# A change to a kernel

A Trainium2 kernel in raw Bass. Each change is traced through the code before it is run; then its result is given, and at the end why.

## The inputs

From the reference program:

~~~python
kernel_name = 'mk_cond_seq_d2_seqx_r4_9d95fd'
~~~

The reference program's inputs, by name, type and shape:

~~~text
x: float32 [8, 512, 256]
cond_1024: float32 [8, 256]
mask_BxS_bf1: bool [8, 512]
mask_BxS_bk0: bool [8, 512]
L0_cond_torus_dist: float32 [1, 512, 512]
L0_cond_ln1_g: float32 [256]
L0_cond_ln1_b: float32 [256]
L0_cond_Wqkv: float32 [256, 768]
L0_cond_Wout: float32 [256, 256]
L0_cond_torus_scale: float32 [16]
L0_cond_ln2_g: float32 [256]
L0_cond_ln2_b: float32 [256]
L0_cond_W1: float32 [256, 1024]
L0_cond_b1: float32 [1024]
L0_cond_W2: float32 [1024, 256]
L0_cond_b2: float32 [256]
L0_cond_Wt: float32 [256, 512]
L0_cond_bt: float32 [512]
L1_cond_qkv_w: float32 [256, 768]
L1_cond_proj_w: float32 [256, 256]
L1_cond_proj_b: float32 [256]
L1_cond_fc1_w: float32 [256, 1024]
L1_cond_fc1_b: float32 [1024]
L1_cond_fc2_w: float32 [1024, 256]
L1_cond_fc2_b: float32 [256]
L1_cond_ada1_w: float32 [256, 256]
L1_cond_ada1_b: float32 [256]
L1_cond_ada2_w: float32 [256, 1536]
L1_cond_ada2_b: float32 [1536]
~~~

## The kernel

This version passes the check below. Parts that the changes do not touch are left out, as marked.

~~~python
from contextlib import ExitStack
import concourse.bass as bass
from concourse import mybir
ALU = mybir.AluOpType
ACT = mybir.ActivationFunctionType
F32 = mybir.dt.float32
F32R = mybir.dt.float32r
U8 = mybir.dt.uint8
I32 = mybir.dt.int32
P = 128
EPS = 1e-5
PAD = 1e30
QUERY_SCALE = (-0.25, 0.25)
def build(nc, d, out):
    B, L, D = d["x"].shape
    H = d["L0_cond_torus_scale"].shape[0]
    F = d["L0_cond_W1"].shape[1]
    HD = D // H
    TT = L // P
    DC = D // P
    FCH = F // P
    HG = 4
    G = H // HG
    SLOT = P // HG
    TERMS = ((0, 0), (0, 1), (1, 0))
    HROWS = len(TERMS) * HD
    MASK_AT = 2 * HROWS
    KROWS = MASK_AT + 1
    UNITS = 2 * H
    HALF = L // 2
    GQ = 2 * G
    TILES = 2 * UNITS
    RING = 6
    EARLY = L - P
    PEAK_AT = KROWS
    ALL_ROWS = KROWS + 4
    ROWS_LOADED = (4 * len(TERMS) + 1) * 16
    N = 2 * B
    DENSE = 3
    assert HD == 16 and TT == 4 and DC == 2 and G == 4 and FCH == 8
    FIRST = {0: [("v", 0)], 1: [("v", 1)], 2: [("t3", 0), ("t3", 1)], 4: [("v", 2)], 5: [("v", 3), ("t1", 0)],
             6: [("t1", 1)], 7: [("wout", 0)], 8: [("wout", 1)], 9: [("wout", 2)], 10: [("wout", 3)],
             11: [("qk", 0)], 12: [("qk", 1)], 13: [("qk", 2)], 14: [("qk", 3)], 15: [("t2", 0), ("t2", 1)],
             17: [("up", 0), ("up", 1), ("up", 2), ("up", 3)], 21: [("up", 4), ("up", 5), ("up", 6), ("up", 7)],
# ... lines 45 to 50 left out
    HEADS = {0: [("v", 3), ("t3", 0), ("t3", 1)], 1: [("t1", 0), ("t1", 1)], 2: [("wout", 0), ("wout", 1)],
             3: [("wout", 2), ("wout", 3), ("qk", 0)], 5: [("qk", 1)],
             6: [("qk", 2)], 7: [("t2", 0), ("t2", 1)], 8: [("qk", 3)],
             10: [("up", 0), ("up", 1), ("up", 2), ("up", 3)], 13: [("up", 4), ("up", 5), ("up", 6), ("up", 7)],
# ... lines 55 to 58 left out
    ANY = {0: [("v", 0), ("v", 1)], 1: [("t3", 0), ("t3", 1)], 2: [("v", 2), ("v", 3)], 3: [("t1", 0), ("t1", 1)],
           4: [("wout", 0)], 5: [("wout", 1)], 6: [("wout", 2)], 7: [("wout", 3)], 9: [("qk", 0)],
           11: [("qk", 1)], 12: [("qk", 2)], 13: [("qk", 3)], 14: [("t2", 0), ("t2", 1)],
           17: [("up", 0), ("up", 1)], 19: [("up", 2), ("up", 3)], 21: [("up", 4), ("up", 5)],
           23: [("up", 6), ("up", 7)], 26: [("down", 0)], 28: [("down", 1)], 30: [("down", 2)], 32: [("down", 3)]}
# ... lines 64 to 71 left out
    BACK = ("t3", "wout", "t2", "up", "down")
# ... lines 73 to 80 left out
    for second in (HEADS, ANY):
# ... lines 82 to 85 left out
        PLACE.append({x: i for i, x in enumerate(order)})
# ... lines 87 to 91 left out
    with ExitStack() as ctx:
        def sb(name, shape, dt=F32):
            return ctx.enter_context(nc.sbuf_tensor(name, shape, dt))
        def ps(name):
            return ctx.enter_context(nc.psum_tensor(name, [P, L], F32))
# ... lines 97 to 100 left out
        x_mid = dram("x_mid", (B, L, D))
        qk_halves = dram("qk_halves", (N, 2, 2, D, L))
        mod_rows = dram("mod_rows", (B, 4 * D))
        flags = dram("flags", (1, 1), I32)
        score = ctx.enter_context(nc.psum_tensor("score", [P, 2, L], F32))
        score_bank = [score[:, i, :] for i in range(2)]
        pair_scores = score[:, :, :].rearrange("p a b -> p (a b)").rearrange("p (t a k) -> p t a k", t=TT, a=2)
        turned_bank = [ps(f"turned{i}") for i in range(2)]
        pv_bank = ps("pv")
        token_bank = pv_bank[:, HALF:L]
# ... lines 111 to 121 left out
        dist = sb("dist", [P, TT, L])
        ln1_gb = sb("ln1_gb", [P, 2, DC])
        ln2_gb = sb("ln2_gb", [P, 2, DC])
        ab = sb("ab", [P, 2, DC, B])
        shifted = sb("shifted", [P, 3, 2, L])
        def shifted_rows(i):
            return shifted[:, i, :, :].rearrange("p a (c n) -> p (a c) n", n=D)
        x_in_t = sb("x_in_t", [P, TT, D])
        x_res = sb("x_res", [P, TT, D])
        x_norm = sb("x_norm", [P, TT, D])
        branch = dist[:, 0:2, :].rearrange("p a (c n) -> p (a c) n", n=D)
        mod = dist[:, 2:4, :].rearrange("p a (c n) -> p (a c) n", n=D)
        res_rows = [shifted_rows(1), x_res[:, :, :]]
        mods = [shifted_rows(0), mod]
        branches = [branch, shifted_rows(2)]
        feat_a = sb("feat_a", [P, 2, DC, L], F32R)
# ... lines 138 to 144 stand in the diff
        no_bias = sb("no_bias", [P, L])
        probs = sb("probs", [P, RING, TT, HALF])
        head_probs = probs[:, :, 0:2, :].rearrange("p r a b -> p r (a b)")
        head_out = sb("head_out", [P, 2, HALF])
        all_out = head_out[:, :, :].rearrange("p a b -> p (a b)")
        inv_sum = sb("inv_sum", [P, TT, HG])
        attn = sb("attn", [P, TT, D])
        hidden = sb("hidden", [P, FCH, L])
        feat_tmp = hidden[:, FCH - DC:FCH, :]
        row_max = sb("row_max", [P, 2 * TT])
        split_peak = sb("split_peak", [P, 4 * TT], F32R)
        peaks = sb("peaks", [4 * TT, P], F32R)
        minus_mean = sb("minus_mean", [P, TT])
        norm_shift = sb("norm_shift", [P, TT])
        stats = sb("stats", [P, 2, TT, 6])
# ... lines 160 to 162 left out
        mask_row = sb("mask_row", [1, L], U8)
        mask_neg = sb("mask_neg", [1, L], F32R)
# ... lines 165 to 168 left out
        raw_qkv_2 = [rows[:, :, :].rearrange("p a b -> p (a b)")[:, 0:3 * D] for rows in (x_norm, attn)]
# ... lines 170 to 176 left out
        early_flag = sb("early_flag", [1, 1], I32)
        cond_t = sb("cond_t", [P, DC, B])
        cond_g = sb("cond_g", [P, DC, B])
        u_t = sb("u_t", [P, DC, B])
        tp = sb("tp", [P, 4, B])
        bt_col = sb("bt_col", [P, 4])
        ada1_col = sb("ada1_col", [P, DC])
        w_t = attn[:, :, :].rearrange("p a b -> p (a b)").rearrange("p (c n) -> p c n", c=DC)
        ada1 = x_res[:, 0:2, :]
        ada2 = hidden[:, 0:6, :].rearrange("p a b -> p (a b)").rearrange("p (c n) -> p c n", c=DC)
        ada = shifted[0:B, :, :, :].rearrange("p a b c -> p (a b c)")[:, 0:6 * D]
        mod_out = x_res[0:B, :, :].rearrange("p a b -> p (a b)")
        names = ("cond_loaded", "wqkv_loaded", "dist_loaded", "rest_loaded", "wout_loaded", "wup_loaded",
                 "down_loaded", "ada_loaded", "masks_loaded", "qkv_high", "out_high", "up_high",
                 "qkv_split", "out_split", "up_split", "pool_consts", "ones_set", "value_ones", "cond_ready", "tp_ready",
                 "ab_ready", "ab_step", "ada1_ready", "silu_ready", "ada_ready", "ada_step", "mod_ready",
                 "early_ready", "early_turned", "flag_step", "flag_ready", "mod_stored", "flag_stored",
                 "x_loaded", "res_loaded", "mask_loaded", "mask_ready", "col_loaded", "col_ready", "vmask_ready",
                 "mod_loaded", "halves_stored0", "halves_stored1", "base_free", "group0_loaded", "group1_loaded",
                 "scores_ready", "scores_used", "bias_ready", "act_bias_ready", "no_bias_set", "peak_ready",
                 "shifted_ready", "turned_ready", "probs_ready", "probs_used", "head_out_ready", "token_ready",
                 "inv_ready", "attn_ready", "dense_ready", "dense_used0", "dense_used1", "dense_used2",
                 "t1_high", "t2_high", "t3_high", "qk_high", "t1_low", "t2_low",
                 "stats_ready0", "stats_ready1", "mean_ready0", "mean_ready1", "var_ready0", "var_ready1",
                 "rstd_ready0", "rstd_ready1", "norm_ready0", "norm_ready1", "bias_added", "mid_ready",
                 "res_ready0", "res_ready1", "scaled", "y_ready", "y_stored", "scale_step", "row_ones", "peak_high",
                 "split_ready", "peak_turned", "peaks_ready", "peaks_loaded", "mean_minus", "norm_shift_ready", "normed",
                 "y_scaled", "y_done", "last_ready")
# ... lines 205 to 210 stand in the diff
            return mods[(m - B) % 2] if short(m) else mod
        def used(piece, n):
            return s[f"dense_used{place(piece, n) % DENSE}"]
        def bank_of(piece, n):
            return dense_bank[place(piece, n) % DENSE]
        def bank_free(eng, piece, n):
            if place(piece, n) >= DENSE:
                eng.wait_ge(s[f"dense_used{place(piece, n) % DENSE}"], place(piece, n) // DENSE)
        def piece_read(eng, piece, n):
            eng.wait_ge(s[f"dense_used{place(piece, n) % DENSE}"], place(piece, n) // DENSE + 1)
        def piece_ready(eng, piece, n):
            eng.wait_ge(s["dense_ready"], place(piece, n) + 1)
        def halves_ready(eng, name, n):
            if n < B and name != "t3":
                eng.wait_ge(s[name + "_low"], DC * n + DC)
            else:
                for c in range(DC):
                    piece_read(eng, (name, c), n)
        def run(eng, prologue, turn, epilogue):
# ... lines 230 to 232 left out
            eng.wait_ge(s["flag_stored"], 16)
            flag = eng.value_load(flags[0:1, 0:1], min_val=0, max_val=1)
            with eng.If(flag > 0):
# ... lines 236 to 240 left out
            with eng.Else():
# ... lines 242 to 246 left out
        def _(sp):
# ... lines 248 to 252 left out
            def x_free(m):
                if m < B:
                    sp.wait_ge(s["norm_ready0"], m + 1)
                else:
                    piece_ready(sp, ("t1", DC - 1), m)
            def load_res(m):
                src = d["x"][m] if m < B else x_mid[m - B]
                sp.dma_start(res_of(m), src.rearrange("(t p) n -> p t n", p=P)).then_inc(s["res_loaded"], 16)
            def load_mod(m):
                sp.dma_start(mod_of(m), mod_rows[m - B].rearrange("(a n) -> a n", n=D).unsqueeze(0)
                             .broadcast_to([P, 4, D])).then_inc(s["mod_loaded"], 16)
            def load_mask(m):
                rows = d["mask_BxS_bf1"] if m < B else d["mask_BxS_bk0"]
                sp.dma_start(mask_row[:, :], rows[m % B:m % B + 1, :]).then_inc(s["mask_loaded"], 16)
                if m >= B:
                    with nc.allow_non_contiguous_dma(reason="the mask laid on partitions"):
                        sp.dma_start(mask_col[:, :], rows[m - B].rearrange("(t p) -> p t", p=P))\
                            .then_inc(s["col_loaded"], 16)
            def store_half(m, c):
                piece_read(sp, ("qk", c), m)
                rows = slice(P * (c // 2), P * (c // 2) + P)
# ... lines 274 to 290 stand in the diff
                    for r, (x, y) in enumerate(TERMS):
                        at = slice(HROWS * a + HD * r, HROWS * a + HD * r + HD)
# ... lines 293 to 300 stand in the diff
            def next_mask(m):
                for i in range(2):
                    sp.wait_ge(s[f"group{i}_loaded"], 2 * ROWS_LOADED * m)
                if m > B:
                    sp.wait_ge(s["vmask_ready"], m - B)
                load_mask(m)
            def store_y(m):
                src = x_norm
                if not short(m):
                    sp.wait_ge(s["y_ready"], m + 1)
                elif m < N - 1:
                    sp.wait_ge(s["y_done"], m - B + 1)
                else:
                    sp.wait_ge(s["last_ready"], 1)
                    src = attn
                dst = x_mid[m] if m < B else out[m - B]
                sp.dma_start(dst.rearrange("(t p) n -> p t n", p=P), src[:, :, :]).then_inc(s["y_stored"], 16)
            def load(dst, src, loaded):
                sp.dma_start(dst, src).then_inc(s[loaded], 16)
            def load_down(pre, down, up_b, down_b):
                load(w_down[:, :, :], d[pre + down].rearrange("(c p) n -> p c n", p=P), "down_loaded")
                load(up_bias[:, :], d[pre + up_b].rearrange("(c p) -> p c", p=P), "down_loaded")
                load(down_bias[:, :], d[pre + down_b].unsqueeze(0).broadcast_to([P, D]), "down_loaded")
            def prologue():
                with nc.allow_non_contiguous_dma(reason="small vectors laid on partitions"):
# ... lines 326 to 334 left out
                    load(scale[:, :], d["L0_cond_torus_scale"].unsqueeze(0).broadcast_to([P, H]), "dist_loaded")
# ... lines 336 to 339 left out
                    load(ada, d["L1_cond_ada2_b"].unsqueeze(0).broadcast_to([B, 6 * D]), "ada_loaded")
# ... lines 341 to 343 left out
                    load(out_bias[:, :], d["L1_cond_proj_b"].unsqueeze(0).broadcast_to([P, D]), "rest_loaded")
                    load(raw_out[0], d["L0_cond_Wout"].rearrange("(c p) n -> p c n", p=P), "wout_loaded")
                    load(raw_up[0], d["L0_cond_W1"].rearrange("(c p) n -> p c n", p=P), "wup_loaded")
                    load_down("L0_cond_", "W2", "b1", "b2")
                x_free(0)
                load_x(1)
                store_half(0, 0)
                store_half(0, 1)
                sp.wait_ge(s["ones_set"], 2)
                load_group(0, 0)
                store_half(0, 2)
                store_half(0, 3)
                load_group(0, 1)
                sp.wait_ge(s["mod_ready"], 1)
                sp.dma_start(mod_rows, mod_out).then_inc(s["mod_stored"], 16)
                sp.wait_ge(s["flag_ready"], 1)
                sp.dma_start(flags, early_flag[:, :]).then_inc(s["flag_stored"], 16)
# ... lines 361 to 368 stand in the diff
                if n == B:
                    sp.wait_ge(s["y_ready"], B - 1)
                    load_res(B - 1)
# ... lines 372 to 383 stand in the diff
                    sp.wait_ge(s["turned_ready"], TILES * B)
                if n == B + 1:
# ... lines 386 to 393 stand in the diff
                    piece_read(sp, ("up", FCH - 2), B - 1)
                    piece_ready(sp, ("down", TT - 1), B - 1)
                    sp.wait_ge(s["bias_added"], TT * B)
# ... lines 397 to 405 stand in the diff
                    return
                if n - 2 >= B:
                    store_y(n - 2)
                if n > 0:
                    if n > 1:
                        sp.wait_ge(s["y_ready"], n - 1)
                    if n == 1:
                        sp.wait_ge(s["mod_stored"], 16)
                    load_res(n - 1)
                    if n - 1 >= B:
                        load_mod(n - 1)
                if n == B - 1:
                    sp.wait_ge(s["y_stored"], 16 * (n - 1))
                    load(raw_qkv_2[0], d["L1_cond_qkv_w"][0:P, :], "wqkv_loaded")
                    piece_ready(sp, ("t3", DC - 1), n - 1)
                    load(raw_qkv_2[1], d["L1_cond_qkv_w"][P:D, :], "wqkv_loaded")
                if n == B:
                    sp.wait_ge(s["scores_used"], TILES * B)
                    load(raw_out[1], d["L1_cond_proj_w"].rearrange("(c p) n -> p c n", p=P), "wout_loaded")
                    load(raw_up[1], d["L1_cond_fc1_w"].rearrange("(c p) n -> p c n", p=P), "wup_loaded")
                if n + 2 < N:
                    x_free(n + 1)
                    load_x(n + 2)
                load_group(n, 2)
                if n < B:
                    load_group(n, 3)
                    next_mask(n + 1)
                    for c in range(4):
                        store_half(n + 1, c)
                    load_group(n + 1, 0)
                    if n > 0:
                        store_y(n - 1)
                    load_group(n + 1, 1)
# ... lines 439 to 442 left out
                load_group(n, 3)
                if n + 1 < N:
                    next_mask(n + 1)
                if n + 1 < N:
                    load_group(n + 1, 0)
                    load_group(n + 1, 1)
                if n == B:
                    store_y(B - 1)
                    piece_read(sp, ("up", FCH - 1), B - 1)
                    piece_read(sp, ("up", FCH - 2), B - 1)
                    piece_ready(sp, ("down", TT - 1), B - 1)
# ... lines 454 to 456 left out
            def epilogue():
                store_y(N - 2)
                if not short(N - 1):
# ... lines 460 to 465 left out
        def _(pool):
# ... lines 467 to 473 left out
            def make_bias(n, u):
                h = HG * (u // 8) + u % 4
                half = u // 4 % 2
                if n > 0 or u > 1:
                    pool.wait_ge(s["scores_used"], TILES * n + 2 * u - 2)
                pool.tensor_scalar(bias[:, u % 2, :, :], dist[:, 2 * half:2 * half + 2, :], scale[:, h:h + 1], 0.0,
                                   ALU.mult, ALU.add).then_inc(s["bias_ready"], 1)
            def subtract_max(n, u):
                for i in range(2):
                    t = 2 * u + i
                    pool.wait_ge(s["scores_used"], TILES * n + t + 1)
# ... lines 485 to 487 left out
            def mask(m):
                pool.wait_ge(s["mask_loaded"], 16 * m + 16)
                pad = -PAD if m < B else PAD
                pool.tensor_scalar(mask_neg[:, :], mask_row[:, :], pad, -pad,
                                   ALU.mult, ALU.add).then_inc(s["mask_ready"], 1)
                pool.wait_ge(s["mask_ready"], m + 1)
            def value_mask(m):
# ... lines 495 to 498 left out
                pool.tensor_copy(v_ext[:, :, :, HD], mask_colf[:, :].unsqueeze(2).broadcast_to([P, TT, H]))\
# ... lines 500 to 503 left out
            def add_shift(m, i):
                if i == 0:
                    pool.wait_ge(s["res_loaded"], 16 * m + 16)
                    pool.wait_ge(s["mod_loaded"], 16 * (m - B) + 16)
                else:
                    piece_ready(pool, ("t2", DC - 1), m)
                pool.tensor_tensor(res_of(m)[:, :, :], res_of(m)[:, :, :],
                                   mod_of(m)[:, 2 * i + 1:2 * i + 2, :].broadcast_to([P, TT, D]), ALU.add)\
                    .then_inc(s[f"res_ready{i}"], 1)
                pool.wait_ge(s[f"res_ready{i}"], m - B + 1)
            def prologue():
# ... lines 515 to 522 left out
                pool.memset(q_rows[MASK_AT:ALL_ROWS, :, :, :].bitcast(F32), 1.0).then_inc(s["ones_set"], 1)
                pool.wait_ge(s["ones_set"], 1)
                pool.memset(k_rows[:, :, :, :, :].bitcast(F32), 0.0).then_inc(s["ones_set"], 1)
# ... lines 526 to 528 left out
            def back(m):
# ... lines 530 to 534 left out
                else:
                    add_shift(m, 0)
                    inverse_std(m, 0)
                    add_shift(m, 1)
# ... lines 539 to 541 left out
                pool.wait_ge(s["mean_minus"], m - B + 1)
                pool.tensor_tensor(norm_shift[:, :], minus_mean[:, :], rstd[:, 1, :], ALU.mult)\
                    .then_inc(s["norm_shift_ready"], 1)
                pool.wait_ge(s["norm_shift_ready"], m - B + 1)
            def finish_y(m):
                pool.wait_ge(s["normed"], m - B + 1)
                pool.tensor_tensor(x_norm[:, :, :], x_norm[:, :, :],
                                   mod_of(m)[:, 2:3, :].broadcast_to([P, TT, D]), ALU.mult).then_inc(s["y_scaled"], 1)
                pool.wait_ge(s["y_scaled"], m - B + 1)
                pool.tensor_tensor(x_norm[:, :, :], x_norm[:, :, :], res_of(m)[:, :, :], ALU.add)\
                    .then_inc(s["y_done"], 1)
                pool.wait_ge(s["y_done"], m - B + 1)
            def short_turn(n):
                if n == B:
                    back(n - 1)
# ... lines 557 to 565 stand in the diff
                if n > B:
                    inverse_std(n - 1, 1)
                    norm_offset(n - 1)
            def turn(n):
                if short(n):
                    short_turn(n)
                    return
                if n < B:
                    make_bias(n, 0)
                    make_bias(n, 1)
                    for k in range(UNITS):
                        subtract_max(n, k)
                        if k + 2 < UNITS and not bias_by_act(k + 2):
                            make_bias(n, k + 2)
                        if k == 2 and n + 1 < B:
# ... lines 581 to 597 left out
            def epilogue():
                if short(N - 1):
                    add_shift(N - 1, 0)
                    inverse_std(N - 1, 0)
                    finish_y(N - 2)
                    add_shift(N - 1, 1)
# ... lines 604 to 608 left out
        def _(pe):
            def products(out_ap, pairs):
                terms = [(left[x], right[y]) for left, right in pairs for x, y in ((0, 0), (0, 1), (1, 0))]
                for i, (left, right) in enumerate(terms):
# ... lines 613 to 620 left out
            def down_chunks(m, first, last):
                for i, c in (divmod(x, FCH) for x in range(first, last)):
                    piece = ("down", i)
                    if i == 0 and c == 0:
                        for last_up in range(DENSE):
                            piece_read(pe, ("up", FCH - 1 - last_up), m)
# ... lines 627 to 633 left out
            def dense(piece, m):
# ... lines 635 to 638 left out
                tokens = slice(P * i, P * i + P)
                every = slice(0, L)
# ... lines 641 to 646 left out
                elif name == "qk" and i == 0:
                    pe.wait_ge(s["qkv_split"], 1 if m < B else 1 + DC)
                    halves_ready(pe, "t1", m)
                elif name == "t3":
                    pe.wait_ge(s["attn_ready"], GQ * m + GQ)
                elif name == "wout" and i == 0:
                    pe.wait_ge(s["out_split"], part)
                    halves_ready(pe, "t3", m)
                elif name == "t2":
# ... lines 656 to 659 left out
                elif name == "up" and i == 0:
# ... lines 661 to 665 left out
                elif name == "qk":
                    col = D * (i % 2) + P * (i // 2)
                    mm = products(bank[:, :], [(halves(w_qkv, c, slice(col, col + P)), halves(feat_a, c, every))
                                               for c in range(DC)])
                elif name == "v":
                    mm = products(bank[:, 0:D], [(halves(feat_a, c, tokens), halves(w_qkv, c, slice(2 * D, 3 * D)))
                                                 for c in range(DC)])
                elif name == "t3":
                    mm = transposes(bank, attn, i)
                elif name == "wout":
                    mm = products(bank[:, 0:D], [(halves(feat_m, c, tokens), halves(w_out, c, slice(0, D)))
                                                 for c in range(DC)])
                elif name == "t2":
# ... lines 679 to 683 left out
            def rows_loaded(n, g):
                pe.wait_ge(s[f"group{g % 2}_loaded"], ROWS_LOADED * (2 * n + g // 2 + 1))
            def scores(n, u):
                g, half, j = u // 8, u // 4 % 2, u % 4
                if u % 8 == 0:
                    rows_loaded(n, g)
                for i in range(2):
                    t = 2 * u + i
                    if n > 0 or t > 1:
                        pe.wait_ge(s["scores_used"], TILES * n + t - 1)
                    q0 = HALF * half + P * i
                    pe.matmul(score_bank[t % 2], q_rows[0:KROWS, g % 2, j // 2, q0:q0 + P],
                              k_rows[0:KROWS, g % 2, j // 2, j % 2, :], start=True, stop=True).then_inc(s["scores_ready"], 1)
            def turn_unit(n, u):
                pe.wait_ge(s["shifted_ready"], UNITS * n + u + 1)
                for pair in range(2):
                    z = 2 * u + pair
                    if n > 0 or z > 1:
                        pe.wait_ge(s["probs_ready"], TILES * n + z - 1)
                    for kk in range(2):
                        kt = 2 * pair + kk
                        for i in range(2):
                            mm = pe.transpose(turned_bank[z % 2][:, HALF * kk + P * i:HALF * kk + P * i + P],
                                              shifted[:, u % 3, i, P * kt:P * kt + P], ident[:, :])
                    mm.then_inc(s["turned_ready"], 1)
            def attend(n, gq):
# ... lines 710 to 714 left out
                pe.wait_ge(s["probs_ready"], TILES * n + 8 * gq + 8)
                if n > 0 or gq > 0:
                    pe.wait_ge(s["attn_ready"], GQ * n + gq)
                for kt in range(TT):
                    for j in range(HG):
                        mm = pe.matmul(pv_bank[SLOT * j:SLOT * j + SLOT, 0:HALF],
                                       v_ext[:, kt, HG * (gq // 2) + j, :],
                                       probs[:, (4 * gq + j) % RING, kt, :], start=(kt == 0), stop=(kt == TT - 1),
                                       skip_group_check=True)
                mm.then_inc(s["probs_used"], 1)
            def to_tokens(n, gq):
                pe.wait_ge(s["head_out_ready"], GQ * n + gq + 1)
                for i in range(2):
                    mm = pe.transpose(token_bank[:, P * i:P * i + P], head_out[:, gq % 2, P * i:P * i + P],
                                      ident[:, :])
                mm.then_inc(s["token_ready"], 1)
            def pair_scores_of(n, q):
                g, pair = q // 2, q % 2
                if pair == 0:
                    rows_loaded(n, g)
                if q > 0 or n > B:
                    pe.wait_ge(s["peaks_ready"], H // 2 * (n - B) + q)
                else:
# ... lines 738 to 745 stand in the diff
                pe.transpose(score_bank[0][0:4 * TT, 0:P], split_peak[:, :].bitcast(F32), ident[:, :])\
# ... lines 747 to 757 stand in the diff
                    piece_read(pe, ("v", TT - 1), n)
                    pe.wait_ge(s["vmask_ready"], n - B + 1)
                pe.wait_ge(s["probs_ready"], TILES * n + TT * HG * (g + 1))
                pe.wait_ge(s["attn_ready"], GQ * n + 2 * g)
                for j in range(HG):
                    mm = pe.matmul(pv_bank[SLOT * j:SLOT * j + SLOT, :], v_ext[:, TT - 1, HG * g + j, :],
                                   head_probs[:, (HG * g + j) % RING, :], start=True, stop=True,
                                   skip_group_check=True)
                mm.then_inc(s["probs_used"], 2)
            def heads_to_tokens(n, g):
                pe.wait_ge(s["head_out_ready"], GQ * n + 2 * g + 2)
                for t in range(TT):
                    mm = pe.transpose(pv_bank[:, P * t:P * t + P], all_out[:, P * t:P * t + P], ident[:, :])
                mm.then_inc(s["token_ready"], 2)
            def prologue():
# ... lines 773 to 783 left out
                for c in range(DC):
                    for k in range(DC):
                        mm = pe.matmul(pv_bank[:, B * c:B * c + B], ada1[:, k, P * c:P * c + P], cond_t[:, k, :],
                                       start=(k == 0), stop=(k == DC - 1))
                mm.then_inc(s["ada1_ready"], 1)
                pe.wait_ge(s["early_ready"], 1)
                pe.transpose(turned_bank[1][0:1, 0:B], early_max[:, :], ident[0:B, 0:B]).then_inc(s["early_turned"], 1)
                pe.wait_ge(s["silu_ready"], DC)
                for c in range(3):
                    for k in range(DC):
                        mm = pe.matmul((score_bank[0], score_bank[1], turned_bank[0])[c][0:B, :], u_t[:, k, :],
                                       ada2[:, k, L * c:L * c + L], start=(k == 0), stop=(k == DC - 1))
                    mm.then_inc(s["ada_ready"], 1)
                pe.wait_ge(s["ada_step"], 3)
# ... lines 798 to 804 stand in the diff
                        attended = p >= 5 and p % 2 == 1
                        if 2 <= p < 2 + H // 2:
                            pair_scores_of(n, p - 2)
                        for k in range(3 * p, 3 * p + 2):
                            for piece, m in pieces(HEADS, k, n):
                                dense(piece, m)
                            if k in HEADS_DOWN:
                                down_chunks(n - 1, *HEADS_DOWN[k])
                        if attended:
                            attend_heads(n, (p - 5) // 2)
                        if 2 <= p < 2 + H // 2:
                            turn_peaks(n, p - 2)
                        if 3 <= p < 3 + H // 2:
                            turned_scores_of(n, p - 3)
# ... lines 819 to 848 left out
        def _(act):
            def take_high(wide, raw, loaded, high, part):
                act.wait_ge(s[loaded], 16 * part)
# ... lines 852 to 855 left out
            def dense(piece, m):
# ... lines 857 to 860 left out
                piece_ready(act, piece, m)
# ... lines 862 to 876 left out
                elif name == "qk":
                    if i == 0:
                        if m > 0:
                            act.wait_ge(s["base_free"], m)
                    act.activation(qk_high[:, i, :], bank[:, :], ACT.Copy,
                                   scale=QUERY_SCALE[m // B] if i % 2 == 0 else 1.0).then_inc(s["qk_high"], 1)
                elif name == "v":
# ... lines 884 to 887 left out
                    act.activation(v_ext[:, i, :, 0:HD], bank[:, 0:D].rearrange("p (h e) -> p h e", h=H),
                                   ACT.Copy, scale=1.0 if m < B else mask_colf[:, i:i + 1])\
                        .then_inc(used(piece, m), 1)
                elif name == "up":
# ... lines 892 to 895 left out
            def make_bias(n, u):
                h = HG * (u // 8) + u % 4
                half = u // 4 % 2
                if n > 0 or u > 1:
                    act.wait_ge(s["scores_used"], TILES * n + 2 * u - 2)
                act.activation(bias[:, u % 2, :, :], dist[:, 2 * half:2 * half + 2, :], ACT.Copy,
                               scale=scale[:, h:h + 1]).then_inc(s["act_bias_ready"], 1)
            def exps(n, u):
                if u == 0 and n > 0:
                    act.wait_ge(s["probs_used"], GQ * n)
                elif u >= RING and (u - RING) % HG == 0:
                    act.wait_ge(s["probs_used"], GQ * n + (u - RING) // HG + 1)
                for pair in range(2):
                    z = 2 * u + pair
                    act.wait_ge(s["turned_ready"], TILES * n + z + 1)
                    act.activation(probs[:, u % RING, 2 * pair:2 * pair + 2, :],
                                   turned_bank[z % 2][:, :].rearrange("p (a c) -> p a c", a=2), ACT.Exp)\
                        .then_inc(s["probs_ready"], 1)
            def take_out(n, gq):
                act.wait_ge(s["probs_used"], GQ * n + gq + 1)
                if n > 0 or gq > 1:
                    act.wait_ge(s["attn_ready"], GQ * n + gq - 1)
                act.activation(head_out[:, gq % 2, :], pv_bank[:, 0:HALF], ACT.Copy).then_inc(s["head_out_ready"], 1)
            def head_exp(n, h):
                if h == 0:
                    act.wait_ge(s["probs_used"], GQ * n)
                elif h >= RING and (h - RING) % HG == 0:
                    act.wait_ge(s["probs_used"], GQ * n + 2 * ((h - RING) // HG + 1))
                act.wait_ge(s["turned_ready"], TILES * n + TT * h + TT)
                act.activation(head_probs[:, h % RING, :], turned_bank[h % 2][:, :], ACT.Exp)\
                    .then_inc(s["probs_ready"], TT)
# ... lines 927 to 933 stand in the diff
                act.wait_ge(s["y_stored"], 16 * m)
                for t in range(TT):
                    ins = act.activation(x_norm[:, t, :], branches[1][:, t, :], ACT.Identity,
                                         scale=rstd[:, 1, t:t + 1], bias=norm_shift[:, t:t + 1])
                ins.then_inc(s["normed"], 1)
            def take_heads_out(n, g):
                act.wait_ge(s["probs_used"], GQ * n + 2 * g + 2)
                act.wait_ge(s["attn_ready"], GQ * n + 2 * g)
                act.activation(all_out, pv_bank[:, :], ACT.Copy).then_inc(s["head_out_ready"], 2)
            def prologue():
                act.wait_ge(s["cond_loaded"], 16 * 6)
                act.activation(cond_g[:, :, :], cond_t[:, :, :], ACT.Gelu_apprx_tanh).then_inc(s["cond_ready"], 1)
                take_high(w_qkv, raw_qkv, "wqkv_loaded", "qkv_high", 1)
                for piece, m in listed(FIRST, -1):
# ... lines 948 to 958 left out
            def turn(n):
                if short(n):
# ... lines 961 to 980 left out
                for k in range(STEPS):
# ... lines 982 to 991 left out
                    if n == B and k == 15:
                        piece_ready(act, ("wout", TT - 1), n - 1)
# ... lines 994 to 999 left out
            def epilogue():
                for piece, m in listed(ANY if chosen["any"] else HEADS, N):
                    dense(piece, m)
                    if piece == ("t3", DC - 1) and short(N - 1):
# ... lines 1004 to 1006 left out
        def _(dve):
# ... lines 1008 to 1029 left out
            def modulate(m, i, tiles):
                out_t, done = ((x_res, "mid_ready"), (x_norm, "y_ready"))[i]
                if tiles[0] == 0:
                    dve.wait_ge(s[f"mean_ready{i}"], m + 1)
                    dve.wait_ge(s["mod_loaded"], 16 * (m - B) + 16)
# ... lines 1035 to 1053 left out
            def scale_branch(m, i):
                dve.wait_ge(s[f"mean_ready{i}"], m + 1)
                dve.wait_ge(s["mod_loaded"], 16 * (m - B) + 16)
# ... lines 1057 to 1073 left out
            def first_norm(what, i, m):
# ... lines 1075 to 1077 left out
                elif i == 0:
# ... lines 1079 to 1081 left out
                elif what == "stats":
                    last_tiles_read("wout", m)
                    norm_stats(m, 1, x_res)
                else:
                    if m + 2 < B:
                        piece_ready(dve, ("t1", DC - 1), m + 2)
# ... lines 1088 to 1105 left out
            def dense(piece, m):
# ... lines 1107 to 1117 left out
                elif name == "qk":
# ... lines 1119 to 1123 left out
                elif name == "wout":
                    if i == 0 and m < B:
                        dve.wait_ge(s["res_loaded"], 16 * m + 16)
                    piece_ready(dve, piece, m)
                    dst, other = (x_res, x_res[:, i, :]) if m < B else (branch, out_bias[:, :])
                    dve.tensor_tensor(dst[:, i, :], other, bank[:, 0:D], ALU.add).then_inc(used(piece, m), 1)
                    if short(m):
                        tile_stats(piece, m, 0)
                elif name == "down":
                    if m < B:
                        dve.wait_ge(s["bias_added"], TT * m + i + 1)
                    elif i == 0:
                        dve.wait_ge(s["down_loaded"], 96)
                    piece_ready(dve, piece, m)
                    if short(m) and i == 0:
                        dve.wait_ge(s["normed"], m - B)
                    dst, other = (x_norm, x_res[:, i, :]) if m < B else \
                        (branches[1] if short(m) else branch, down_bias[:, :])
                    dve.tensor_tensor(dst[:, i, :], other, bank[:, 0:D], ALU.add).then_inc(used(piece, m), 1)
                    if short(m):
# ... lines 1144 to 1147 left out
            def shift_scores(n, u):
                for i in range(2):
# ... lines 1150 to 1155 left out
                    dve.wait_ge(s["scores_ready"], TILES * n + t + 1)
# ... lines 1157 to 1164 left out
                if n >= B:
                    for i in range(2):
                        t = 2 * u + i
                        dve.wait_ge(s["scores_used"], TILES * n + t + 1)
# ... lines 1169 to 1171 left out
            def divide(n, gq):
                dve.wait_ge(s["token_ready"], GQ * n + gq + 1)
                if gq == 0 and n > 0:
                    piece_ready(dve, ("t3", DC - 1), n - 1)
                heads = token_bank[:, 0:2 * P].rearrange("p (i j e) -> p i j e", i=2, e=SLOT)
                dve.reciprocal(inv_sum[:, 0:2, :], heads[:, :, :, HD]).then_inc(s["inv_ready"], 1)
                dve.wait_ge(s["inv_ready"], GQ * n + gq + 1)
                g, t0 = gq // 2, 2 * (gq % 2)
                for i in range(2):
                    ins = dve.tensor_tensor(attn[:, t0 + i, HG * HD * g:HG * HD * (g + 1)]
                                            .rearrange("p (j e) -> p j e", j=HG), heads[:, i, :, 0:HD],
                                            inv_sum[:, i, :].unsqueeze(2).broadcast_to([P, HG, HD]), ALU.mult)
                ins.then_inc(s["attn_ready"], 1)
            def peaks_of(n, q):
                count = H // 2 * (n - B) + q + 1
                dve.wait_ge(s["scores_ready"], TILES * n + 2 * TT * (q + 1))
# ... lines 1188 to 1196 left out
            def take_peaks(n, q):
# ... lines 1198 to 1201 left out
                dve.tensor_scalar(peaks[:, :], score_bank[0][0:4 * TT, 0:P], -1.0, None, ALU.mult)\
                    .then_inc(s["peaks_ready"], 1)
            def divide_heads(n, g):
                dve.wait_ge(s["token_ready"], GQ * n + 2 * g + 2)
                if g == 0:
                    piece_ready(dve, ("t3", DC - 1), n - 1)
                heads = pv_bank[:, :].rearrange("p (t j e) -> p t j e", t=TT, e=SLOT)
                dve.reciprocal(inv_sum[:, :, :], heads[:, :, :, HD]).then_inc(s["inv_ready"], 2)
                dve.wait_ge(s["inv_ready"], GQ * n + 2 * g + 2)
                dve.tensor_tensor(attn[:, :, HG * HD * g:HG * HD * (g + 1)].rearrange("p t (j e) -> p t j e", j=HG),
                                  heads[:, :, :, 0:HD],
                                  inv_sum[:, :, :].unsqueeze(3).broadcast_to([P, TT, HG, HD]), ALU.mult)\
                    .then_inc(s["attn_ready"], 2)
            def prologue():
                dve.memset(v_ext[:, :, :, :], 0.0).then_inc(s["value_ones"], 1)
                dve.wait_ge(s["value_ones"], 1)
                dve.memset(v_ext[:, :, :, HD], 1.0).then_inc(s["value_ones"], 1)
# ... lines 1219 to 1221 left out
                dve.tensor_tensor(tp[:, :, :], token_bank[:, 0:4 * B].rearrange("p (c b) -> p c b", c=4),
                                  bt_col[:, :].unsqueeze(2).broadcast_to([P, 4, B]), ALU.add).then_inc(s["ab_step"], 1)
# ... lines 1224 to 1226 left out
                for x in range(2):
                    ins = dve.tensor_tensor(ab[:, x, :, :], tp[:, 0:2, :],
                                            ln1_gb[:, x, :].unsqueeze(2).broadcast_to([P, DC, B]), ALU.mult)
# ... lines 1230 to 1240 left out
                dve.tensor_reduce(early_any[:, :], turned_bank[1][0:1, 0:B], mybir.AxisListType.X, ALU.max)\
# ... lines 1242 to 1244 left out
                for c in range(3):
                    dve.wait_ge(s["ada_ready"], c + 1)
                    bank = (score_bank[0], score_bank[1], turned_bank[0])[c]
                    dve.tensor_tensor(ada[:, L * c:L * c + L], bank[0:B, :], ada[:, L * c:L * c + L], ALU.add)\
# ... lines 1249 to 1260 left out
            def turn(n):
                if short(n):
# ... lines 1263 to 1294 left out
                for k in range(STEPS):
# ... lines 1296 to 1306 left out
                    if n >= B and k in ANY_NORM:
# ... lines 1308 to 1310 left out
                        elif n == B and i == 0:
# ... lines 1312 to 1323 left out
                elif n > B:
                    second_norm("stats", 1, n - 1)
            def epilogue():
                if short(N - 1):
# ... lines 1328 to 1363 left out
~~~

## The check

Each version is built for the chip and then run in the instruction-level simulator with its race detector on. The run must end, and the outputs must be finite and agree with the reference within bounds. A version can fail by a data race, a semaphore race, a deadlock, NaN or inf, wrong values, a read of memory that it has not written, or a refusal by the build. The simulator fills memory that was never written with NaN and refuses most reads of bytes that still belong to an earlier tile.

## Change 1, to the kernel above

~~~diff
--- before.py
+++ after.py
@@ -138,7 +138,7 @@
         feat_m = sb("feat_m", [P, 2, DC, L], F32R)
         qk_high = sb("qk_high", [P, 4, L], F32R)
         qk_low = sb("qk_low", [P, 4, L], F32R)
-        q_rows = sb("q_rows", [ALL_ROWS, 2, HG // 2, L], F32R)
+        q_rows = sb("q_rows", [ALL_ROWS, G, HG // 2, L], F32R)
         k_rows = sb("k_rows", [ALL_ROWS, 2, HG // 2, 2, L], F32R)
         v_ext = sb("v_ext", [P, TT, H, SLOT])
         bias = sb("bias", [P, 2, 2, L])
@@ -205,6 +205,8 @@
         s = {name: sem(name) for name in names}
         def short(n):
             return n >= B and not chosen["any"]
+        def key_slot(g):
+            return slice(L - P * (g // 2 + 1), L - P * (g // 2))
         def res_of(m):
             return res_rows[(m - B) % 2] if short(m) else x_res[:, :, :]
         def mod_of(m):
@@ -274,17 +276,31 @@
                 stored = s[f"halves_stored{c // 2}"]
                 sp.dma_start(qk_halves[m, 0, c % 2, rows, :], qk_high[:, c, :].bitcast(F32)).then_inc(stored, 16)
                 sp.dma_start(qk_halves[m, 1, c % 2, rows, :], qk_low[:, c, :].bitcast(F32)).then_inc(stored, 16)
+            def load_few(m, g):
+                sp.wait_ge(s[f"halves_stored{g // 2}"], 64 * m + 64)
+                sp.wait_ge(s["mask_ready"], m + 1)
+                if m > B:
+                    sp.wait_ge(s["turned_ready"], TILES * (m - 1) + TILES // G * (g + 1))
+                loaded = s[f"group{g % 2}_loaded"]
+                rows = slice(HG * HD * g, HG * HD * (g + 1))
+                for a in range(2):
+                    for r, (x, y) in enumerate(TERMS):
+                        at = slice(HROWS * a + HD * r, HROWS * a + HD * r + HD)
+                        sp.dma_start(q_rows[at, g, :, :].bitcast(F32),
+                                     qk_halves[m, x, 0, rows, :].rearrange("(h a e) n -> a e h n", a=2, e=HD)[a])\
+                            .then_inc(loaded, 16)
+                        sp.dma_start(k_rows[at, g % 2, :, a, key_slot(g)].bitcast(F32),
+                                     qk_halves[m, y, 1, rows, L - P:L]
+                                     .rearrange("(h a e) n -> a e h n", a=2, e=HD)[a]).then_inc(loaded, 16)
+                sp.dma_start(k_rows[MASK_AT:KROWS, g % 2, :, :, key_slot(g)].rearrange("p h a n -> p (h a) n").bitcast(F32),
+                             mask_neg[:, L - P:L].bitcast(F32).unsqueeze(1).broadcast_to([1, HG, P])).then_inc(loaded, 16)
             def load_group(m, g):
                 sp.wait_ge(s[f"halves_stored{g // 2}"], 64 * m + 64)
-                if g == 2 and not short(m):
+                if g == 2:
                     sp.sem_inc(s["base_free"], 1)
                 sp.wait_ge(s["mask_ready"], m + 1)
-                few = short(m) and (m > B or g > 1)
-                if few:
-                    sp.wait_ge(s["turned_ready"], TILES * m + TILES // G * (g - 1))
-                elif m > 0 or g > 1:
+                if m > 0 or g > 1:
                     sp.wait_ge(s["scores_ready"], TILES * m + TILES // G * (g - 1))
-                keys = slice(L - P, L) if few else slice(0, L)
                 loaded = s[f"group{g % 2}_loaded"]
                 rows = slice(HG * HD * g, HG * HD * (g + 1))
                 for a in range(2):
@@ -293,8 +309,8 @@
                         sp.dma_start(q_rows[at, g % 2, :, :].bitcast(F32),
                                      qk_halves[m, x, 0, rows, :].rearrange("(h a e) n -> a e h n", a=2, e=HD)[a])\
                             .then_inc(loaded, 16)
-                        sp.dma_start(k_rows[at, g % 2, :, a, keys].bitcast(F32),
-                                     qk_halves[m, y, 1, rows, keys].rearrange("(h a e) n -> a e h n", a=2, e=HD)[a])\
+                        sp.dma_start(k_rows[at, g % 2, :, a, :].bitcast(F32),
+                                     qk_halves[m, y, 1, rows, :].rearrange("(h a e) n -> a e h n", a=2, e=HD)[a])\
                             .then_inc(loaded, 16)
                 sp.dma_start(k_rows[MASK_AT:KROWS, g % 2, :, :, :].rearrange("p h a n -> p (h a) n").bitcast(F32),
                              mask_neg[:, :].bitcast(F32).unsqueeze(1).broadcast_to([1, HG, L])).then_inc(loaded, 16)
@@ -361,8 +377,8 @@
                 for a in range(2):
                     for x in range(2):
                         at = PEAK_AT + 2 * a + x
-                        sp.dma_start(k_rows[at:at + 1, :, :, a, L - P:L].bitcast(F32),
-                                     q_rows[MASK_AT:KROWS, :, :, 0:P].bitcast(F32)).then_inc(s["row_ones"], 16)
+                        sp.dma_start(k_rows[at:at + 1, :, :, a, :].bitcast(F32),
+                                     q_rows[MASK_AT:KROWS, 0:2, :, :].bitcast(F32)).then_inc(s["row_ones"], 16)
             def short_turn(n):
                 sp.wait_ge(s["halves_stored1"], 64 * n + 64)
                 sp.sem_inc(s["base_free"], 1)
@@ -372,12 +388,17 @@
                     sp.wait_ge(s["scores_used"], TILES * B)
                     load(raw_out[1], d["L1_cond_proj_w"].rearrange("(c p) n -> p c n", p=P), "wout_loaded")
                     load(raw_up[1], d["L1_cond_fc1_w"].rearrange("(c p) n -> p c n", p=P), "wup_loaded")
+                if n == B:
+                    for g in range(2):
+                        sp.wait_ge(s[f"group{g}_loaded"], ROWS_LOADED * (2 * B + 1))
+                        load_few(B, 2 + g)
                 if n + 2 < N:
                     x_free(n + 1)
                     load_x(n + 2)
                 if n + 1 < N:
                     for c in range(4):
                         store_half(n + 1, c)
+                    next_mask(n + 1)
                 if n - 2 >= B:
                     store_y(n - 2)
                 if n == B:
@@ -386,8 +407,9 @@
                     sp.wait_ge(s["y_ready"], B)
                 load_res(n)
                 load_mod(n)
-                load_group(n, 2)
-                load_group(n, 3)
+                if n + 1 < N:
+                    load_few(n + 1, 0)
+                    load_few(n + 1, 1)
                 if n == B:
                     store_y(B - 1)
                     piece_read(sp, ("up", FCH - 1), B - 1)
@@ -397,9 +419,8 @@
                     with nc.allow_non_contiguous_dma(reason="small vectors laid on partitions"):
                         load_down("L1_cond_", "fc2_w", "fc1_b", "fc2_b")
                 if n + 1 < N:
-                    next_mask(n + 1)
-                    load_group(n + 1, 0)
-                    load_group(n + 1, 1)
+                    load_few(n + 1, 2)
+                    load_few(n + 1, 3)
             def turn(n):
                 if short(n):
                     short_turn(n)
@@ -557,9 +578,10 @@
                 else:
                     add_shift(n - 1, 0)
                     inverse_std(n - 1, 0)
+                    piece_ready(pool, ("up", 0), n - 1)
+                    add_shift(n - 1, 1)
                     if n - 2 >= B:
                         finish_y(n - 2)
-                    add_shift(n - 1, 1)
                 if n + 1 < N:
                     mask(n + 1)
                     value_mask(n + 1)
@@ -738,8 +760,8 @@
                     pe.wait_ge(s["scores_used"], TILES * B)
                 for t in range(TT):
                     mm = pe.matmul(score[:, t // 2, HALF * (t % 2):HALF * (t % 2) + HALF],
-                                   q_rows[0:KROWS, g % 2, pair, P * t:P * t + P],
-                                   k_rows[0:KROWS, g % 2, pair, :, L - P:L], start=True, stop=True)
+                                   q_rows[0:KROWS, g, pair, P * t:P * t + P],
+                                   k_rows[0:KROWS, g % 2, pair, :, key_slot(g)], start=True, stop=True)
                 mm.then_inc(s["scores_ready"], 2 * TT)
             def turn_peaks(n, q):
                 pe.wait_ge(s["split_ready"], H // 2 * (n - B) + q + 1)
@@ -747,11 +769,13 @@
                     .then_inc(s["peak_turned"], 1)
             def turned_scores_of(n, q):
                 g, pair = q // 2, q % 2
+                if n == B and q == 0:
+                    pe.wait_ge(s["row_ones"], 64)
                 pe.wait_ge(s["peaks_loaded"], 16 * (H // 2 * (n - B) + q + 1))
                 for a in range(2):
                     h = 2 * q + a
                     pe.wait_ge(s["probs_ready"], TILES * n + (TT * (h - 1) if n > B or h > 0 else 0))
-                    pe.matmul(turned_bank[a][:, :], k_rows[:, g % 2, pair, a, L - P:L], q_rows[:, g % 2, pair, :],
+                    pe.matmul(turned_bank[a][:, :], k_rows[:, g % 2, pair, a, key_slot(g)], q_rows[:, g, pair, :],
                               start=True, stop=True).then_inc(s["turned_ready"], TT)
             def attend_heads(n, g):
                 if g == 0:
@@ -798,7 +822,6 @@
                 pe.wait_ge(s["flag_step"], 1)
                 pe.wait_ge(s["value_ones"], 1)
                 pe.wait_ge(s["ones_set"], 2)
-                pe.wait_ge(s["row_ones"], 64)
             def turn(n):
                 if short(n):
                     for p in range(HEAD_STEPS):
@@ -927,7 +950,7 @@
             def load_peaks(n, q):
                 g, pair = q // 2, q % 2
                 act.wait_ge(s["peaks_ready"], H // 2 * (n - B) + q + 1)
-                act.dma_start(q_rows[PEAK_AT:ALL_ROWS, g % 2, pair, :].bitcast(F32), peaks[:, :].bitcast(F32))\
+                act.dma_start(q_rows[PEAK_AT:ALL_ROWS, g, pair, :].bitcast(F32), peaks[:, :].bitcast(F32))\
                     .then_inc(s["peaks_loaded"], 16)
             def normalize(m):
                 act.wait_ge(s["norm_shift_ready"], m - B + 1)
~~~

### Trace

1. Hunks in order.
- q_rows goes from 2 to G=4 group slots.
- key_slot(g) is new: 384:512 for g 0,1 and 256:384 for g 2,3.
- load_few is new. It touches q_rows[g], k_rows[g%2], mask_neg and group{g%2}_loaded. load_group loses its `few` arm and always moves full keys.
- The row_ones DMAs cover all 512 keys.
- SP short_turn gains load_few(B,2/3) behind group waits, moves next_mask earlier, and loads head n+1 groups 0,1 and then 2,3.
- Pool waits for ("up",0) and does add_shift(n-1,1) before finish_y(n-2).
- PE pair_scores_of and turned_scores_of index q_rows by g and keys by key_slot. The row_ones wait moves from the PE prologue to the first turned_scores_of.
- ACT load_peaks writes q_rows[.., g, pair, :].

2. Space. HD=16 gives HROWS=48, MASK_AT=96, KROWS=97, ALL_ROWS=101. q_rows is 4*2*512*4 = 16384 B, up 8192. The printed tensors sum to about 167800 B: dist 8192, shifted 12288, three x tiles 12288, feat_a and feat_m 16384, qk_high and qk_low 16384, q_rows and k_rows 32768, v_ext 8192, bias 8192, no_bias 2048, probs 24576, head_out 2048, attn 4096, hidden 16384, masks 2560, small ones about 1400 B. The usable size is about 208 KiB. The weight tiles are in left-out lines; split qkv, out and up plus a plain down would be 40960 B, leaving about 4 KB for biases and identity. The total cannot be formed exactly, and the printed lines show no overflow.

3. Are new q_rows bytes written before they are read? `pool.memset(q_rows[MASK_AT:ALL_ROWS, :, :, :]...)` covers all four groups on rows 96..100. Rows 0..95 of groups 2,3 come from load_few before pair_scores_of reads them behind rows_loaded. Rows 97..100 come from load_peaks before turned_scores_of waits for peaks_loaded. All are written.

4. row_ones. Destination k_rows[at:at+1, :, :, a, :] is [1,2,2,512]; source q_rows[96:97, 0:2, :, :] is [1,2,2,512]. SP waited `ones_set` 2 earlier, which covers both memsets. No load writes rows 97..100 of k_rows, and ordinary scores read only 0:KROWS. The first reader is turned_scores_of(B,0), behind `row_ones` 64 = 4 DMAs * 16. The wait still precedes its only kind of reader.

5. Head B. load_group(B,0/1) in turn B-1 puts full keys in slots 0,1. load_few(B,2) then overwrites keys 256:384 of k_rows slot 0, after `sp.wait_ge(s[f"group{g}_loaded"], ROWS_LOADED * (2 * B + 1))`. ROWS_LOADED = 13*16 = 208. Each earlier head gave 416 per parity, so 208*(2B+1) is exactly all of load_group(B,g). The overwrite is ordered, and head B reads group 0 at 384:512 only. No conflict.

6. Reuse for m=B+1. load_few(m,g) waits `turned_ready` >= 64*(m-1)+16*(g+1). Each of 8 pairs gives two increments of TT=4... per head, 16 heads * 4 = 64, so one group of four heads gives 16. g=0 waits 64B+16, g=3 waits 64B+64. q_rows[g] and the key slot had the same group of head m-1 as last user. The Trainium skill (TensorE) says matmuls complete in program order, so the pair scores issued earlier are finished too. The data slots are safely reused.

7. Masks. next_mask(n+1) waits both group semaphores at 416*(n+1), so all mask_neg readers of head n are complete; for n=B that includes load_few(B,2/3). mask_row and mask_col are also safe: vmask_ready m-B covers value_mask of the previous head. Could mask_colf change while ACT still uses it for v(n)? SP reaches next_mask after store_half(n+1,3), whose qk evacuation follows v 3 of head n on ACT. The waits inside value_mask are left out; nothing printed breaks this.

8. Can Pool and SP block each other? In turn n>B SP issues next_mask before store_y(n-2). Pool needs ("up",0) of n-1, which PE issues at k=10, p=3; by then PE has needed only group 0 of head n, loaded in turn n-1. Pool then does finish_y(n-2), whose normed needs y_stored from turn n-1, and mask(n+1), whose load SP has already issued. SP's load_few(n+1,0) then gets mask_ready. No cycle appears. add_shift(n-1,1) and finish_y(n-2) use res_of slots of opposite parity, so their exchange is harmless.

9. Counts on group0_loaded for m=B+1. Two loads increment it: load_few(B+1,0) with 13 DMAs and load_few(B+1,2) with 13. PE's `rows_loaded` for g=0 waits 208*(2(B+1)+1) = 208*(2B+3), for g=2 208*(2B+4). Does anything hold the second load until the first has finished? After load_few(B+1,0) and (B+1,1), SP does store_y(B-1), waits on up and down pieces of head B-1, and enters load_few(B+1,2). Its waits are halves_stored1, mask_ready and `turned_ready` 64B+48. That last one comes from head B's matmuls, which read head B's rows; it says nothing about the group 0 DMAs of head B+1.

10. The removed arm compared. `few` waited `turned_ready` >= TILES*m+16*(g-1) with the same m, so group 2 of head m was issued only after PE had passed rows_loaded(m,0) and used group 0. load_few uses TILES*(m-1), and that ordering is gone. The explicit group wait in step 5 exists only under `if n == B` for head B's groups.

11. Could another line complete the order? Turn n+1's next_mask waits group counts, but it comes after all four loads. load_res, load_mod and store_y use other semaphores. Issue order on SP does not help: the Trainium skill (DMA engines) says completion is not FIFO per issuing engine, and that two in-flight DMAs sharing a semaphore can fill an earlier wait's count. So increments of load_few(B+1,2) can help reach 208*(2B+3) while a group 0 DMA is pending. The same holds for groups 1 and 3 on group1_loaded, and for later short heads.

12. Weighing. Data slots, ones rows, masks and Pool order close. Space has a modest unknown. The shared group semaphore has two unordered batches against an intermediate wait in every short head after B, provided the short path is taken. A consequent read of unloaded rows is possible only on some timings, whereas the ambiguous increments are structural. The first failure expected is a semaphore race at PE's rows_loaded for head B+1.

Verdict before the run: it fails with a semaphore race (chance of passing: 14 in 100).

### Result

The version failed with a semaphore race.

~~~text
SemaphoreRace: PE (I-18837) waits for semaphore $144 group0_loaded >= 3952, which can be met by SP (I-1577) (incremented it to 3760), SP (I-1578) (incremented it to 3776), SP (I-1579) (incremented it to 3792), SP (I-1580) (incremented it to 3808), SP (I-1581) (incremented it to 3824), SP (I-1582) (incremented it to 3840), SP (I-1583) (incremented it to 3856), SP (I-1584) (incremented it to 3872), SP (I-1585) (incremented it to 3888), SP (I-1586) (incremented it to 3904), SP (I-1587) (incremented it to 3920), SP (I-1588) (incremented it to 3936), SP (I-1589) (incremented it to 3952) and also by SP (I-1618) (incremented it to 3968), SP (I-1619) (incremented it to 3984), SP (I-1620) (incremented it to 4000), SP (I-1621) (incremented it to 4016), SP (I-1622) (incremented it to 4032), SP (I-1623) (incremented it to 4048), SP (I-1624) (incremented it to 4064), SP (I-1625) (incremented it to 40
~~~

## Trying a fix

Steps 9 to 11 found this. The message's 3952 is 208*19, PE's group 0 count for head B+1; SP I-1618 onward belongs to the second batch. `load_few` must first wait for its parity's earlier batches, which covers groups 1 and 3 too. The message is cut.

~~~diff
--- before.py
+++ after.py
@@ -278,4 +278,5 @@
                 sp.dma_start(qk_halves[m, 1, c % 2, rows, :], qk_low[:, c, :].bitcast(F32)).then_inc(stored, 16)
             def load_few(m, g):
+                sp.wait_ge(s[f"group{g % 2}_loaded"], ROWS_LOADED * (2 * m + g // 2))
                 sp.wait_ge(s[f"halves_stored{g // 2}"], 64 * m + 64)
                 sp.wait_ge(s["mask_ready"], m + 1)
~~~

For g 2 and 3 the wait asks for 208*(2m+1), every increment that PE's intermediate wait counts, so later increments are ordered after them. For g 0 and 1 it repeats the count in `next_mask`. All awaited DMAs are already issued and do not depend on a later SP step, so no new cycle appears. The left-out waits of `value_mask`, beside the earlier `next_mask`, are the main remaining risk. Chance of passing: 80 in 100.

The patched version passed the check.

The pass confirms that the added wait cures the fault; the patched version was not run on a chip. The cause's "must first wait" is too strong: a semaphore for each of the four groups would also separate the counts. The wait gives up overlap between the two batches of one parity. For g 2 and 3 of head B it repeats the waits that already stand under `if n == B`.

## Why change 1 failed

A load that adds to a shared completion semaphore has to be ordered after the wait that does not count it, or after every increment which that wait counts. The first half is the rule that the removed `few` arm met through `turned_ready` of the same head: PE raises it that far only after it has passed its group 0 wait. On a chip, completion is not FIFO, as the DMA page of the Trainium skill states, so PE could run on unloaded rows.

The trace in hindsight. The forecast was right. Step 9 decided it by asking what holds the second batch back, and steps 10 and 11 closed it. Step 2's weight sum (40960 B) was a guess about left-out lines; the build accepted the version, so space is settled. Steps 7 and 8 also leaned on left-out waits. The patched version keeps the earlier `next_mask` and the changed Pool order and passed, so the check found no fault in either; the left-out waits themselves stay unseen.

To carry over. When a change lets DMA loads run further ahead, check for each intermediate wait on a shared completion semaphore that the next batch's issue is held until that wait has passed or its own batch has landed; data-slot reuse waits on the previous head do not show it.
